# A change to a kernel

A Trainium2 kernel in raw Bass. Each change is traced through the code before it is run; then its result is given, and at the end why.

## The inputs

From the reference program:

~~~python
kernel_name = 'mk_adaln_d2_jaxref_r8_d7e0b1'
~~~

The reference program's inputs, by name, type and shape:

~~~text
L0_attn_x: float32 [1, 2048, 128]
L0_attn_W_q: float32 [128, 128]
L0_attn_W_dkv: float32 [128, 32]
L0_attn_W_uk: float32 [32, 128]
L0_attn_W_uv: float32 [32, 128]
L0_attn_W_o: float32 [128, 128]
L0_attn_ln_gamma: float32 [32]
L0_attn_ln_beta: float32 [32]
L0_ffn_Wr: float32 [8, 128]
L0_ffn_W1: float32 [8, 128, 512]
L0_ffn_W2: float32 [8, 512, 128]
L0_c: float32 [1, 128]
L0_wmod: float32 [128, 768]
L1_attn_Wq: float32 [16, 8, 8]
L1_attn_Wk: float32 [16, 8, 8]
L1_attn_Wv: float32 [16, 8, 8]
L1_attn_Wo: float32 [128, 128]
L1_ffn_gate_w: float32 [8, 128]
L1_ffn_expert_gate: float32 [8, 352, 128]
L1_ffn_expert_up: float32 [8, 352, 128]
L1_ffn_expert_down: float32 [8, 128, 352]
L1_ffn_shared_gate: float32 [352, 128]
L1_ffn_shared_up: float32 [352, 128]
L1_ffn_shared_down: float32 [128, 352]
L1_c: float32 [1, 128]
L1_wmod: float32 [128, 768]
~~~

## The kernel

This version passes the check below. Parts that the changes do not touch are left out, as marked.

~~~python
import numpy as np
import concourse.bass as bass
from concourse import mybir
from concourse.alu_op_type import AluOpType as ALU
from contextlib import ExitStack
F32 = mybir.dt.float32
BF = mybir.dt.bfloat16
U32 = mybir.dt.uint32
I32 = mybir.dt.int32
ACT = mybir.ActivationFunctionType
AX = mybir.AxisListType
P = 128
T = 2048
D = 128
H, HD = 16, 8
TILES = T // P
CH = 512
NC4 = T // CH
TPC = CH // P
# ... lines 20 to 25 stand in the diff
GH = 4
NG = H // GH
SHIFT0 = 96
MXBUF = 3
RTILES1 = 2 * T // P + E8 - 1
SLOTS = RTILES1 + 1
ROWS1 = SLOTS * P
F16 = mybir.dt.float16
C_ID, C_MN, C_MT, C_UP, C_BD, C_I8, C_IT, C_TH, C_IL, C_TK, C_TR, C_RS, C_IH, C_W = 0, 128, 256, 384, 512, 640, 648, 688, 704, 832, 864, 904, 1032, 1072
# ... lines 35 to 52 left out
def schedule():
# ... lines 54 to 71 left out
    while k < len(base) or s < NST or norms:
        b = len(rot) % MXBUF
        if norms and norms[0][0] <= pe or (k == len(base) and s == NST):
            _, kind, x = norms.pop(0)
# ... lines 76 to 133 left out
ORDER, ROT, _ = schedule()
# ... lines 135 to 137 left out
class Count:
    def __init__(self, sem):
        self.sem, self.value = sem, 0
# ... lines 141 to 143 left out
def open_first(nc, m, dram):
    with ExitStack() as ctx:
        sb = lambda n, s, d=F32: ctx.enter_context(nc.sbuf_tensor(n, s, d))
        free_q, free_k = (t[1][:].bitcast(F32).rearrange("p j t -> p (j t)") for t in (m.QS, m.KS))
        xn, hT = free_q[:, 0:T].rearrange("p (b d) -> p b d", d=D), free_q[:, T:2 * T]
# ... lines 149 to 156 left out
        ln = LayerNorm(nc, ctx, m, 0, xn)
        parts, bank = m.parts, m.bank
# ... lines 159 to 163 left out
        silu_done, bc_done, cols_ready, rows_ready, rows_out = (m.sem(n) for n in ("silu_done", "bc_done", "cols_ready", "rows_ready", "rows_out"))
        gates, modc_ready, weights_ready = Count(m.sem("gates_chain")), Count(m.sem("modc_ready")), m.sem("weights_ready")
# ... lines 166 to 181 left out
        with nc.Block() as block:
            @block.sync
            def _(sp):
# ... lines 185 to 211 left out
            def _(pe):
                def turn(c):
                    if c >= 2:
                        pe.wait_ge(ht_ready, c - 1)
                    ln.wait_chunk(pe, c)
                    for t4 in range(TPC):
                        mm = pe.transpose(bank[1 + c % 2][:, t4 * P:(t4 + 1) * P], xn[:, c * TPC + t4], m.consts[:, C_ID:C_ID + P])
                    mm.then_inc(turned, 1)
# ... lines 220 to 284 left out
            def _(act):
# ... lines 286 to 298 left out
                def split(n):
                    hi(n)
                    if n:
                        mid(n - 1)
# ... lines 303 to 452 left out
class LayerNorm:
    def __init__(self, nc, ctx, m, n, xn):
        self.xn, self.taken = xn, 0
        self.roots = (0, NC4, NC4 + 1, 2 * NC4 + 1)[n]
        sb = lambda name, s: ctx.enter_context(nc.sbuf_tensor(f"{name}_ln{n}", s, F32))
        self.m, self.base = m, n * NC4
        self.st, self.mv = sb("st", [P, TILES, 6]), sb("mv", [P, TILES, 2])
        self.a, self.root, self.y, self.t, self.shift = (sb(k, [P, TILES]) for k in "a root y t shift".split())
        self.chain, self.var_ready, self.root_done, self.xn_ready = m.ln_chain, m.sem("ln_var"), m.sem("ln_root"), m.sem("ln_xn")
        self.shift_ready, self.shifts = m.sem("ln_shift"), n // 2 * NC4
# ... lines 463 to 495 left out
def open_second(nc, m, dram):
    with ExitStack() as ctx:
        sb = lambda name, s, d=F32: ctx.enter_context(nc.sbuf_tensor(f"{name}_pj1", s, d))
        hT, xn, got = sb("hT", [P, T]), sb("xn", [P, TILES, D]), sb("got", [P, TILES, 2, D])
        res = [sb(f"res{i}", [P, CH]) for i in range(2)]
        ln = LayerNorm(nc, ctx, m, 2, xn)
        parts, bank = m.parts, m.bank
# ... lines 503 to 505 left out
        turned, ht_ready, v_ready, v_out, proj_ready, hi_done, r_done, mid_done, lo_done = (m.sem("pj1_" + k) for k in names)
# ... lines 507 to 510 left out
            def _(sp):
                load_rows(sp, m, 0, dram, got)
                clear_shift(sp, m, dram, 0, m.sem("first_in0"))
                for c in range(2):
                    for i in range(2):
                        sp.wait_ge(lo_done, 2 * c + i + 1)
                        store(sp, m, 1, dram, i, cols(c), m.sem(f"stored{c}"))
                    if c == 0:
                        sp.wait_ge(m.sem("stored0"), 16 * 3)
                        load_q(sp, m, 1, dram, 0, cols(0), m.sem("first_in0"))
                        load_k(sp, m, 1, dram, 0, cols(0), m.sem("first_in0"))
                for i in range(2):
                    sp.wait_ge(lo_done, NS - 1 + i)
                    store(sp, m, 1, dram, i, slice(T // 2, T), m.sem("stored2"))
            @block.tensor
            def _(pe):
                def turn(c):
                    ln.wait_chunk(pe, c)
                    if c >= 2:
                        pe.wait_ge(ht_ready, c - 1)
                    for t4 in range(TPC):
                        mm = pe.transpose(bank[c % 2][:, t4 * P:(t4 + 1) * P], xn[:, c * TPC + t4], m.consts[:, C_ID:C_ID + P])
                    mm.then_inc(turned, 1)
# ... lines 534 to 615 left out
            def _(g):
                for n, (i, c) in enumerate(steps):
                    g.wait_ge(mid_done, n + 1)
                    g.tensor_tensor(parts[i][:, 2, cols(c)], res[n % 2][:], parts[i][:, 1, cols(c)], ALU.subtract).then_inc(lo_done, 1)
# ... lines 620 to 623 left out
def store(sp, m, L, dram, i, cols, done):
    dst = bass.AP(dram[f"{('q_parts', 'k_parts')[i]}{L}"].tensor, cols.start, [[T, P], [P * T, 3], [1, cols.stop - cols.start]])
    sp.dma_start(dst, m.parts[i][:, :, cols]).then_inc(done, 16)
# ... lines 627 to 673 left out
def attention(nc, m, L, dram, weight_loads, ln):
    with ExitStack() as ctx:
        sb = lambda name, s, d=F32: ctx.enter_context(nc.sbuf_tensor(f"{name}_at{L}", s, d))
# ... lines 677 to 704 left out
        with nc.Block() as block:
            @block.sync
            def _(sp):
# ... lines 708 to 726 left out
            def _(g):
# ... lines 728 to 752 left out
            def _(pe):
# ... lines 754 to 826 left out
                for item in ORDER:
# ... lines 828 to 831 left out
                    else:
                        _, s, half = item
# ... lines 834 to 838 left out
            def _(act):
# ... lines 840 to 844 left out
                for s, (g, Q, kb) in enumerate(STEPS):
                    off = step_off(s)
                    act.wait_ge(av_done, SB + s + 1)
                    for half in range(2):
                        act.wait_ge(st_ready[half], SB + s + 1)
                        act.activation(probs[:, s % 2, 2 * half:2 * half + 2, off:CH], st[half][:, :, off:CH], ACT.Exp,
                                       scale=SCALE).then_inc(exp_done[half], 1)
# ... lines 852 to 855 left out
            def _(v):
                if L == 0:
                    v.sem_inc(mx_free, MXBUF)
                for k, (kind, x) in enumerate(ROT):
# ... lines 860 to 879 left out
                    elif kind == "turn":
                        if x >= 4:
                            v.wait_ge(shift_set[x % 4], 16 * (L * (NU // 4) + x // 4))
                        v.tensor_copy(shrow[:, x % 4, :], buf[:].bitcast(BF)[0:2 * GH, 0:CH]).then_inc(shift_row, 1)
# ... lines 884 to 887 left out
                    elif kind == "out":
                        xs = m.x[:, x * TPC:(x + 1) * TPC].rearrange("p b d -> p (b d)")
                        v.tensor_tensor(xs, xs, buf[:], ALU.add).then_inc(mx_free, 1)
                        v.wait_ge(mx_free, RB + k + 1 + MXBUF)
                        ln.stats(v, x)
                    else:
                        g, Q = UNITS[x]
                        sums = buf[:].rearrange("p (q j c) -> p q j c", j=GH, c=32)
                        v.reciprocal(rec[:, x % 2], sums[:, :, :, HD]).then_inc(rec_ready, 1)
# ... lines 897 to 903 stand in the diff
        S3 = [P, TILES, E8]
        eq, cand, sel2 = (sb(k, S3) for k in "eq cand sel2".split())
        m1, m2, ix, sm, dif, ex = (sb(k, [P, TILES]) for k in "m1 m2 ix sm dif ex".split())
        both, run, based, rank = sb("both", [P, E8, TILES]), sb("run", [P, E8, TILES]), sb("based", [P, E8, TILES]), sb("rank", S3)
# ... lines 908 to 916 left out
        reach, zero8, ones = sb("reach", [P, 40]), sb("zero8", [P, P]), sb("ones", [P, P])
        xn = m.rows[:]
        ln.xn = xn
        lo_ready, hi_ready, found_ready = (m.sem("rt_" + n) for n in "lo hi found".split())
        grid = sb("grid", [P, 40, E8])
        turned, ht_ready, logits_ready, counted = (m.sem("rt_" + n) for n in "turned ht logits counted".split())
# ... lines 923 to 931 left out
        with nc.Block() as block:
            @block.sync
            def _(sp):
                for c in range(NC4):
                    ln.wait_chunk(sp, c)
                    sp.dma_start(dram[f"table{L}"].rearrange("(b p) d -> p b d", p=P)[:, c * TPC:(c + 1) * TPC],
                                 m.rows[:, c * TPC:(c + 1) * TPC]).then_inc(m.sem("rt_stored"), 16)
            @block.tensor
            def _(pe):
                def turn(c):
                    ln.wait_chunk(pe, c)
                    for t4 in range(TPC):
                        mm = pe.transpose(m.bank[c][:, t4 * P:(t4 + 1) * P], xn[:, c * TPC + t4], C[:, C_ID:C_ID + P])
                    mm.then_inc(turned, 1)
                turn(0)
                for c in range(NC4):
                    if c + 1 < NC4:
                        turn(c + 1)
                    pe.wait_ge(ht_ready, s4 + c + 1)
                    for b in range(c * TPC, (c + 1) * TPC):
                        mm = pe.matmul(m.bank[4][:, b * E8:(b + 1) * E8], hT[:, b * P:(b + 1) * P], m.wr[L], start=True, stop=True)
                mm.then_inc(logits_ready, 1)
                if shared:
                    shared.products(pe, 0, 2)
# ... lines 956 to 977 stand in the diff
                for c in range(NC4):
                    act.wait_ge(turned, s4 + c + 1)
                    act.activation(hT[:, c * CH:(c + 1) * CH], m.bank[c][:], ACT.Identity, bias=m.modc[:, 4 * L + 2:4 * L + 3],
                                   scale=m.modc[:, 4 * L + 3:4 * L + 4]).then_inc(ht_ready, 1)
                act.wait_ge(exp_in, L + 1)
                if L == 0:
                    act.activation(ex[:], dif[:], ACT.Exp).then_inc(exp_out, 1)
                else:
                    act.activation(f2(shifted[:]), f2(shifted[:]), ACT.Exp)
# ... lines 987 to 992 stand in the diff
                for c in range(NC4):
                    ln.normalise(v, c)
                v.memset(ones[:], 1.).then_inc(both_ready, 1)
                v.memset(zero8[:], 0.).then_inc(k.sem, 1)
                v.tensor_copy(m.iota[:], C[:, C_IL:C_IL + P]).then_inc(k.sem, 1)
                own = lambda n=1: v.wait_ge(k.sem, k.next(n))
                own(2)
                v.wait_ge(logits_ready, L + 1)
                for src, top, oh in ((val, m1, oh1), (sel2[:], m2, oh2)):
                    v.tensor_reduce(top[:], src, AX.X, ALU.max).then_inc(k.sem, 1)
# ... lines 1003 to 1005 left out
                    v.tensor_tensor(cand[:], eq[:], iota, ALU.mult).then_inc(k.sem, 1)
                    own()
                    v.tensor_reduce(ix[:], cand[:], AX.X, ALU.min).then_inc(k.sem, 1)
# ... lines 1009 to 1038 left out
                v.tensor_tensor(rank[:], total[:].rearrange("p e b -> p b e"), counts[:, 0:P].rearrange("p (e b) -> p b e", b=TILES), ALU.add).then_inc(k.sem, 1)
                own()
                v.tensor_tensor(ranked[:].rearrange("p i b e -> p i (b e)"), ohs[:].rearrange("p i b e -> p i (b e)"),
                                f2(rank[:]).unsqueeze(1).to_broadcast([P, 2, P]), ALU.mult).then_inc(k.sem, 1)
                own()
                v.tensor_reduce(slot[:], ranked[:].rearrange("p i b e -> p (i b) e"), AX.X, ALU.add).then_inc(k.sem, 1)
# ... lines 1045 to 1052 left out
                own()
                S32 = [P, 2 * TILES, SLOTS]
                v.tensor_tensor(is_hi[:], C[:, C_IH:C_IH + SLOTS].unsqueeze(1).to_broadcast(S32), hi[:].unsqueeze(2).to_broadcast(S32),
                                ALU.is_equal).then_inc(hi_ready, 1)
                for t in range(2 * TILES):
# ... lines 1058 to 1063 stand in the diff
                v.scalar_tensor_tensor(empty[:], found[0], 0., C[:, C_TR:C_TR + SLOTS], ALU.is_equal, ALU.mult).then_inc(k.sem, 1)
                own(2)
                v.scalar_tensor_tensor(row[:], found[0], 2., second[:], ALU.mult, ALU.add).then_inc(k.sem, 1)
                own()
                v.scalar_tensor_tensor(m.dest[:], row[:], -2., empty[:], ALU.add, ALU.add).then_inc(m.sem("rt_dest"), 1)
                v.wait_ge(exp_out, L + 1)
                if L == 0:
                    v.tensor_scalar(sm[:], ex[:], 1., None, ALU.add).then_inc(k.sem, 1)
                    own()
                else:
                    v.tensor_reduce(sm[:], shifted[:], AX.X, ALU.add).then_inc(k.sem, 1)
                    own()
                    v.tensor_scalar(sm[:], sm[:], 1e-20, 1., ALU.mult, ALU.add).then_inc(k.sem, 1)
                    own()
                    v.tensor_tensor(sm[:], sm[:], ex[:], ALU.add).then_inc(k.sem, 1)
                    own()
                    v.tensor_tensor(grid[:], C[:, C_IT:C_IT + 40].unsqueeze(2).to_broadcast([P, 40, E8]),
                                    texp[:].unsqueeze(1).to_broadcast([P, 40, E8]), ALU.is_ge).then_inc(k.sem, 1)
# ... lines 1082 to 1105 stand in the diff
    g.indirect_dma_start(out=dram[f"eo{L}"], out_offset=bass.IndirectOffsetOnAxis(ap=m.dest[:, n:n + 1], axis=0),
                         in_=rows, in_offset=None).then_inc(done, 16)
class SharedExpert:
    BANKS = (7, 6, 0, 2)
    def __init__(self, m, gw, uw, dw):
        self.m, self.gw, self.uw, self.dw = m, gw, uw, dw
        free = [q[:].bitcast(F32).rearrange("p j t -> p (j t)") for q in (m.QS[0], m.QS[1], m.KS[0])]
        place = lambda k: free[k // 8][:, k % 8 * CH:(k % 8 + 1) * CH]
        self.hid, self.up = [place(2 * n) for n in range(3 * NC4)], [place(2 * n + 1) for n in range(3 * NC4)]
        (self.gu_ready, self.act_out, self.hid_ready, self.down_ready, self.x_done, self.folded) = (
            m.sem("sh_" + n) for n in "gu act_out hid down x folded".split())
    def products(self, pe, first, last):
        m, S = self.m, E8
        for n in range(first, last):
            c, f = divmod(n, 3)
            o, w = BLOCKS1[f]
            if n >= 2:
                pe.wait_ge(self.act_out, 2 * (n - 1))
            for z, wt in enumerate((self.gw, self.uw)):
                mm = pe.matmul(m.bank[2 * (n % 2) + z][0:w], wt[:, S, o:o + w], m.hT[:, c * CH:(c + 1) * CH], start=True, stop=True)
            mm.then_inc(self.gu_ready, 1)
    def down(self, pe, c):
        m, S = self.m, E8
        pe.wait_ge(self.folded, 1)
        pe.wait_ge(self.hid_ready, 3 * c + 3)
        if c >= 2:
            pe.wait_ge(self.act_out, 2 * (9 + c))
        for t4 in range(TPC):
            for f, (o, w) in enumerate(BLOCKS1):
                mm = pe.matmul(m.bank[self.BANKS[c]][:, t4 * P:(t4 + 1) * P], self.hid[3 * c + f][0:w, t4 * P:(t4 + 1) * P],
                               self.dw[0:w, S, f], start=f == 0, stop=f == 2)
        mm.then_inc(self.down_ready, 1)
    def on_act(self, act):
        for n in range(3 * NC4):
            w = BLOCKS1[n % 3][1]
            act.wait_ge(self.gu_ready, n + 1)
            act.activation(self.hid[n][0:w], self.m.bank[2 * (n % 2)][0:w], ACT.Silu).then_inc(self.act_out, 1)
            act.copy(self.up[n][0:w], self.m.bank[2 * (n % 2) + 1][0:w]).then_inc(self.act_out, 1)
# ... lines 1144 to 1357 stand in the diff
        added, written = m.sem("cb_added"), m.sem("cb_written")
        with nc.Block() as block:
            @block.vector
            def _(v):
                for c in range(NC4):
                    add_rows(v, m, 1, c, got)
            @block.scalar
            def _(act):
                for c in range(NC4):
                    scale_rows(act, m, 1, c, got)
            @block.sync
            def _(sp):
                load_rows(sp, m, 1, dram, got)
                for c in range(NC4):
                    sp.wait_ge(added, (TPC + 1) * (NC4 + c + 1))
                    sp.dma_start(out[0].rearrange("(b p) d -> p b d", p=P)[:, c * TPC:(c + 1) * TPC], m.x[:, c * TPC:(c + 1) * TPC]).then_inc(written, 16)
                sp.wait_ge(written, 16 * NC4)
class Memory:
    def __init__(self, nc, ctx):
        sb = lambda n, s, d=F32: ctx.enter_context(nc.sbuf_tensor(n, s, d))
        self.sems = {}
        self.new_sem = lambda n: ctx.enter_context(nc.semaphore(n))
        self.x, self.vall = sb("x", [P, TILES, D]), sb("vall", [P, TILES, D])
# ... lines 1381 to 1387 stand in the diff
        o = 0
        for name, w in PACK:
            at[name], o = self.pack[:, o:o + w], o + w
        self.consts, self.wq, self.wdkv = at["consts"], at["wq0"], at["wdkv"]
# ... lines 1392 to 1396 left out
        self.modc, self.gates = sb("modc", [P, 8]), sb("gates", [P, 4, D])
        self.iota = sb("iota", [P, P], F16)
        self.token, self.dest, self.share = sb("token", [P, SLOTS], U32), sb("dest", [P, SLOTS], U32), sb("share", [P, 2, TILES])
        self.tile_expert = sb("tile_expert", [P, 40], I32)
# ... lines 1401 to 1403 left out
        self.bank = [self.st[0][:, 0], self.st[0][:, 1], self.st[1][:, 0], self.st[1][:, 1]] + [b[:] for b in self.mxb] + [self.avb[:]]
        self.ln_chain, self.pj_chain, self.rt_chain = (Count(self.sem(n)) for n in ("ln_chain", "pj_chain", "rt_chain"))
        self.weights_total = 0
    def sem(self, name):
        if name not in self.sems:
            self.sems[name] = self.new_sem(name)
        return self.sems[name]
def adaln_two_layers(nc, *aps):
    dram = dict(zip(INPUTS, aps))
    out = aps[-1]
    for L in range(2):
# ... lines 1415 to 1417 left out
        dram[f"eo{L}"] = nc.dram_tensor(f"eo{L}", [2 * T + (0, ROWS1)[L], D], F32).ap()
    with ExitStack() as ctx:
        m = Memory(nc, ctx)
        open_first(nc, m, dram)
        for L in range(2):
            if L:
                open_second(nc, m, dram)
            with ExitStack() as wctx:
                if L == 0:
                    w1 = m.weights[:, 0:E8 * FF0].rearrange("p (e f) -> p e f", f=FF0)
                    w2 = m.weights[:, E8 * FF0:2 * E8 * FF0].rearrange("p (k d) -> p k d", d=D)
# ... lines 1429 to 1436 stand in the diff
                m.weights_total += len(weight_loads)
                ln = LayerNorm(nc, wctx, m, 2 * L + 1, None)
# ... lines 1439 to 1451 stand in the diff
    a = {k: np.asarray(v) for k, v in i.items()}
    q = np.arange(P)
    consts = np.zeros((P, C_W), np.float32)
    consts[:, C_ID:C_ID + P] = np.eye(P)
    consts[:, C_MN:C_MN + P] = np.where(q[None, :] <= q[:, None], 0, NEG)
# ... lines 1457 to 1465 left out
    consts[:, C_TK:C_TK + 2 * TILES] = np.tile(P * np.arange(TILES), 2)[None, :] + q[:, None] + 1
    consts[:, C_TR:C_TR + SLOTS] = 2 * T + 2 + P * np.arange(SLOTS)[None, :] + q[:, None]
    half = HD // 2
    inv = (np.float32(1.0) / np.float32(10000.0) ** (np.arange(half, dtype=np.float32) / np.float32(half))).astype(np.float32)
    ang = (np.arange(T, dtype=np.float32)[None, :] * inv[:, None]).astype(np.float32)
    ones = np.zeros((2 * GH, GH, T), np.dtype("bfloat16"))
    for j in range(GH):
        ones[2 * j:2 * j + 2, j] = 1
# ... lines 1474 to 1480 stand in the diff
    return {
        "x": a["L0_attn_x"][0], "cos": by_row(np.cos(ang)), "sin": by_row(np.sin(ang)),
        "zo": ones, "zrow": np.zeros((2 * GH, T), np.dtype("bfloat16")),
        "mod": np.concatenate([a["L0_c"].T, a["L1_c"].T, a["L0_wmod"], a["L1_wmod"]], 1),
# ... lines 1485 to 1490 left out
def kernel(**inputs):
# ... lines 1492 to 1496 left out
    for name in INPUTS:
        a = np.ascontiguousarray(laid[name])
        arrays[f"in_{name}_dram"] = a
        args.append(nc.dram_tensor(f"in_{name}_dram", a.shape, mybir.dt.from_np(a.dtype), kind="ExternalInput").ap())
    args.append(nc.dram_tensor("out_0_dram", (1, T, D), F32, kind="ExternalOutput").ap())
# ... lines 1502 to 1504 left out
~~~

## The check

Each version is built for the chip and then run in the instruction-level simulator with its race detector on. The run must end, and the outputs must be finite and agree with the reference within bounds. A version can fail by a data race, a semaphore race, a deadlock, NaN or inf, wrong values, a read of memory that it has not written, or a refusal by the build. The simulator fills memory that was never written with NaN and refuses most reads of bytes that still belong to an earlier tile.

## Change 1, to the kernel above

~~~diff
--- before.py
+++ after.py
@@ -20,6 +20,9 @@
 LAT = 32
 E8 = 8
 FF0, FF1 = 512, 352
+FB0, FB1 = FF0 // P, 3
+FP1 = FB1 * P
+TAKEN1 = 12
 EPS = 1e-5
 NEG = -1e30
 SCALE = float(1 / np.sqrt(np.float32(HD)))
@@ -897,7 +900,7 @@
                         v.wait_ge(rec_ready, UB + x + 1)
                         v.tensor_tensor(att[:, TPC * Q:TPC * Q + TPC, GH * g:GH * g + GH], sums[:, :, :, 0:HD],
                                         rec[:, x % 2].unsqueeze(3).to_broadcast([P, TPC, GH, HD]), ALU.mult).then_inc(mx_free, 1)
-def route(nc, m, L, dram, ln, shared=None):
+def route(nc, m, L, dram, ln, experts, shared=None):
     with ExitStack() as ctx:
         sb = lambda name, s, d=F32: ctx.enter_context(nc.sbuf_tensor(f"{name}_rt{L}", s, d))
         hT = m.hT
@@ -956,22 +959,27 @@
                 pe.wait_ge(both_ready, 2 * L + 2)
                 pe.matmul(counts[:, 0:P], C[:, C_UP:C_UP + P], f2(both[:]), start=True, stop=True)
                 pe.matmul(counts[:, P:2 * P], ones[:], f2(both[:]), start=True, stop=True).then_inc(counted, 1)
-                if shared:
-                    shared.products(pe, 2, 7)
-                pe.wait_ge(hi_ready, L + 1)
-                for t8 in range(4):
-                    if shared:
-                        shared.products(pe, 7 + t8, 8 + t8)
+                def inverse(t8):
                     pe.wait_ge(lo_ready, L * 4 + t8 + 1)
                     for t in range(8 * t8, 8 * t8 + 8):
                         mm = pe.matmul(found[0], told[:, t], is_hi[:, t], start=t == 0, stop=t == 2 * TILES - 1, skip_group_check=True)
                         if t >= TILES:
                             mm = pe.matmul(found[1], told[:, t], is_hi[:, t], start=t == TILES, stop=t == 2 * TILES - 1, skip_group_check=True)
-                mm.then_inc(found_ready, 1)
+                    return mm
                 if shared:
-                    shared.products(pe, 11, 12)
+                    shared.products(pe, 2, 6)
+                pe.wait_ge(hi_ready, L + 1)
+                inverse(0)
+                if shared:
+                    shared.products(pe, 6, 7)
+                inverse(1)
+                inverse(2)
+                inverse(3).then_inc(found_ready, 1)
+                if shared:
+                    shared.products(pe, 7, 12)
                     for c in range(NC4):
                         shared.down(pe, c)
+                experts.on_tensor(pe)
             @block.scalar
             def _(act):
                 ln.take_root(act)
@@ -987,6 +995,7 @@
                     act.activation(ex[:], dif[:], ACT.Exp).then_inc(exp_out, 1)
                 if shared:
                     shared.on_act(act)
+                experts.on_act(act)
             @block.vector
             def _(v):
                 ln.invert(v)
@@ -1058,6 +1067,8 @@
                     ins = v.tensor_scalar(told[:, t], m.iota[:], lo[:, t:t + 1], C[:, C_TK + t:C_TK + t + 1], ALU.is_equal, ALU.mult)
                     if t % 8 == 7:
                         ins.then_inc(lo_ready, 1)
+                if shared:
+                    shared.hidden(v, 0, 6)
                 v.wait_ge(found_ready, L + 1)
                 v.tensor_scalar(m.token[:], found[0], -1., 0., ALU.add, ALU.max).then_inc(token_ready, 1)
                 v.tensor_scalar(second[:], found[1], 0., None, ALU.is_gt).then_inc(k.sem, 1)
@@ -1082,24 +1093,24 @@
                     own()
                     v.tensor_reduce(reach[:], grid[:], AX.X, ALU.add).then_inc(k.sem, 1)
                     own()
-                    v.tensor_scalar(m.tile_expert[:], reach[:], float(E8 - 1), None, ALU.min).then_inc(k.sem, 1)
-                    own()
+                    v.tensor_scalar(m.tile_expert[:], reach[:], float(E8 - 1), None, ALU.min).then_inc(m.sem("rt_experts"), 1)
                 v.reciprocal(m.share[:, 0], sm[:]).then_inc(k.sem, 1)
                 own()
                 v.tensor_tensor(m.share[:, 1], ex[:], m.share[:, 0], ALU.mult).then_inc(k.sem, 1)
                 own()
                 if shared:
-                    shared.on_vector(v)
+                    shared.hidden(v, 6, 3 * NC4)
+                    shared.add(v)
+                experts.on_vector(v)
             @block.gpsimd
             def _(g):
                 if shared:
                     shared.on_pool(g)
                 g.wait_ge(m.sem("rt_stored"), 16 * NC4 * (L + 1))
                 g.wait_ge(token_ready, L + 1)
-                for n in range(TPC):
-                    take(g, m, L, dram, n)
+                experts.on_pool(g)
 def take(g, m, L, dram, n):
-    e, t4 = (n % 4, 0) if L else (n // TPC % 4, n % TPC)
+    e, t4 = (n % TAKEN1, 0) if L else (n // TPC % 4, n % TPC)
     g.indirect_dma_start(out=m.got[e][:, t4], out_offset=None, in_=dram[f"table{L}"],
                          in_offset=bass.IndirectOffsetOnAxis(ap=m.token[:, n:n + 1], axis=0)).then_inc(m.sem(f"f{L}_taken{e}"), 16)
 def put(g, m, L, dram, n, rows, done):
@@ -1144,214 +1155,183 @@
     def on_pool(self, g):
         down = self.dw[:, E8]
         g.tensor_tensor(down, down, self.m.gates[:, 3:4, :].to_broadcast([P, 3, D]), ALU.mult).then_inc(self.folded, 1)
-    def on_vector(self, v):
-        for n in range(3 * NC4):
+    def hidden(self, v, first, last):
+        for n in range(first, last):
             w = BLOCKS1[n % 3][1]
             v.wait_ge(self.act_out, 2 * n + 2)
             v.tensor_tensor(self.hid[n][0:w], self.hid[n][0:w], self.up[n][0:w], ALU.mult).then_inc(self.hid_ready, 1)
+    def add(self, v):
         for c in range(NC4):
             v.wait_ge(self.down_ready, c + 1)
             xs = self.m.x[:, c * TPC:(c + 1) * TPC].rearrange("p b d -> p (b d)")
             v.tensor_tensor(xs, xs, self.m.bank[self.BANKS[c]], ALU.add).then_inc(self.x_done, 1)
             v.wait_ge(self.x_done, c + 1)
-def experts0(nc, m, dram, w1, w2):
-    with ExitStack() as ctx:
-        sb = lambda name, s, d=F32: ctx.enter_context(nc.sbuf_tensor(f"{name}_f0", s, d))
-        rows = m.got
-        hT = [sb(f"hTf{i}", [P, CH]) for i in range(2)]
-        hid = [sb(f"hid{i}", [P, TPC, CH]) for i in range(2)]
-        eo = [sb(f"eo{i}", [P, TPC, D]) for i in range(4)]
-        taken, stored = [m.sem(f"f0_taken{i}") for i in range(4)], [m.sem(f"f0_stored{i}") for i in range(4)]
-        turned, ht_ready, up_ready, hid_ready, down_ready, eo_ready = (m.sem("f0_" + n) for n in "turned ht up hid down eo".split())
-        FB = FF0 // P
-        bank = m.bank
-        with nc.Block() as block:
-            @block.gpsimd
-            def _(g):
-                def take_expert(e):
-                    if e >= 4:
-                        g.wait_ge(turned, e - 3)
-                    for t4 in range(TPC):
-                        take(g, m, 0, dram, e * TPC + t4)
-                for e in range(1, 4):
-                    take_expert(e)
-                g.wait_ge(m.sem("rt_dest"), 1)
-                for e in range(E8):
-                    for t4 in range(TPC):
-                        g.wait_ge(eo_ready, e * TPC + t4 + 1)
-                        put(g, m, 0, dram, e * TPC + t4, eo[e % 4][:, t4], stored[e % 4])
-                    if e + 4 < E8:
-                        take_expert(e + 4)
-                for i in range(4):
-                    g.wait_ge(stored[i], 16 * TPC * E8 // 4)
-            @block.tensor
-            def _(pe):
-                def turn(e):
-                    pe.wait_ge(taken[e % 4], 16 * TPC * (e // 4 + 1))
-                    for t4 in range(TPC):
-                        mm = pe.transpose(bank[e % 2][:, t4 * P:(t4 + 1) * P], rows[e % 4][:, t4], m.consts[:, C_ID:C_ID + P])
-                    mm.then_inc(turned, 1)
-                turn(0)
-                for e in range(E8):
-                    pe.wait_ge(ht_ready, e + 1)
-                    for f in range(FB):
-                        if e:
-                            pe.wait_ge(hid_ready, (e - 1) * FB + f + 1)
-                        pe.matmul(bank[2 + f][:], w1[:, e, f * P:(f + 1) * P], hT[e % 2][:], start=True, stop=True).then_inc(up_ready, 1)
-                    if e + 1 < E8:
-                        turn(e + 1)
-                    if e >= 2:
-                        pe.wait_ge(eo_ready, (e - 1) * TPC)
-                    for t4 in range(TPC):
-                        for f in range(FB):
-                            if t4 == 0:
-                                pe.wait_ge(hid_ready, e * FB + f + 1)
-                            mm = pe.matmul(bank[6 + e % 2][:, t4 * P:(t4 + 1) * P], hid[e % 2][:, f, t4 * P:(t4 + 1) * P], w2[:, e * FB + f],
-                                           start=f == 0, stop=f == FB - 1)
-                    mm.then_inc(down_ready, 1)
-            @block.scalar
-            def _(act):
-                def modulate(e):
-                    act.wait_ge(turned, e + 1)
-                    act.activation(hT[e % 2][:], bank[e % 2][:], ACT.Identity, bias=m.modc[:, 2:3], scale=m.modc[:, 3:4]).then_inc(ht_ready, 1)
-                modulate(0)
-                for e in range(E8):
-                    for f in range(FB):
-                        if e >= 2 and f == 0:
-                            act.wait_ge(down_ready, e - 1)
-                        act.wait_ge(up_ready, e * FB + f + 1)
-                        act.activation(hid[e % 2][:, f], bank[2 + f][:], ACT.Gelu).then_inc(hid_ready, 1)
-                    if e + 1 < E8:
-                        modulate(e + 1)
-            @block.vector
-            def _(v):
-                for e in range(E8):
-                    if e >= 4:
-                        v.wait_ge(stored[e % 4], 16 * TPC * (e // 4))
-                    v.wait_ge(down_ready, e + 1)
-                    for t4 in range(TPC):
-                        v.tensor_tensor(eo[e % 4][:, t4], bank[6 + e % 2][:, t4 * P:(t4 + 1) * P], m.gates[:, 1], ALU.mult).then_inc(eo_ready, 1)
+class Experts0:
+    def __init__(self, nc, ctx, m, dram, w1, w2):
+        sb = lambda n, s, d=F32: ctx.enter_context(nc.sbuf_tensor(f"{n}_f0", s, d))
+        self.m, self.dram, self.w1, self.w2, self.rows = m, dram, w1, w2, m.got
+        self.hT = [m.vall[:, 4 * i:4 * i + 4].rearrange("p b d -> p (b d)") for i in range(2)]
+        self.hid = [sb(f"hid{i}", [P, TPC, CH]) for i in range(2)]
+        self.eo = [m.hT[:, i * CH:(i + 1) * CH].rearrange("p (b d) -> p b d", d=D) for i in range(4)]
+        self.taken, self.stored = [m.sem(f"f0_taken{i}") for i in range(4)], [m.sem(f"f0_stored{i}") for i in range(4)]
+        (self.turned, self.ht_ready, self.up_ready, self.hid_ready, self.down_ready, self.eo_ready) = (
+            m.sem("f0_" + n) for n in "turned ht up hid down eo".split())
+    def on_pool(self, g):
+        def take_expert(e):
+            if e >= 4:
+                g.wait_ge(self.turned, e - 3)
+            for t4 in range(TPC):
+                take(g, self.m, 0, self.dram, e * TPC + t4)
+        for e in range(4):
+            take_expert(e)
+        g.wait_ge(self.m.sem("rt_dest"), 1)
+        for e in range(E8):
+            for t4 in range(TPC):
+                g.wait_ge(self.eo_ready, e * TPC + t4 + 1)
+                put(g, self.m, 0, self.dram, e * TPC + t4, self.eo[e % 4][:, t4], self.stored[e % 4])
+            if e + 4 < E8:
+                take_expert(e + 4)
+        for i in range(4):
+            g.wait_ge(self.stored[i], 16 * TPC * E8 // 4)
+    def on_tensor(self, pe):
+        m, bank, rows, hT, hid = self.m, self.m.bank, self.rows, self.hT, self.hid
+        def turn(e):
+            pe.wait_ge(self.taken[e % 4], 16 * TPC * (e // 4 + 1))
+            for t4 in range(TPC):
+                mm = pe.transpose(bank[e % 2][:, t4 * P:(t4 + 1) * P], rows[e % 4][:, t4], m.consts[:, C_ID:C_ID + P])
+            mm.then_inc(self.turned, 1)
+        turn(0)
+        for e in range(E8):
+            pe.wait_ge(self.ht_ready, e + 1)
+            for f in range(FB0):
+                if e:
+                    pe.wait_ge(self.hid_ready, (e - 1) * FB0 + f + 1)
+                pe.matmul(bank[2 + f][:], self.w1[:, e, f * P:(f + 1) * P], hT[e % 2][:], start=True, stop=True).then_inc(self.up_ready, 1)
+            if e + 1 < E8:
+                turn(e + 1)
+            if e >= 2:
+                pe.wait_ge(self.eo_ready, (e - 1) * TPC)
+            elif e == 0:
+                pe.wait_ge(m.sem("rt_dest"), 1)
+            for t4 in range(TPC):
+                for f in range(FB0):
+                    if t4 == 0:
+                        pe.wait_ge(self.hid_ready, e * FB0 + f + 1)
+                    mm = pe.matmul(bank[6 + e % 2][:, t4 * P:(t4 + 1) * P], hid[e % 2][:, f, t4 * P:(t4 + 1) * P], self.w2[:, e * FB0 + f],
+                                   start=f == 0, stop=f == FB0 - 1)
+            mm.then_inc(self.down_ready, 1)
+    def on_act(self, act):
+        m, bank, hT, hid = self.m, self.m.bank, self.hT, self.hid
+        def modulate(e):
+            act.wait_ge(self.turned, e + 1)
+            act.activation(hT[e % 2][:], bank[e % 2][:], ACT.Identity, bias=m.modc[:, 2:3], scale=m.modc[:, 3:4]).then_inc(self.ht_ready, 1)
+        modulate(0)
+        for e in range(E8):
+            for f in range(FB0):
+                if e >= 2 and f == 0:
+                    act.wait_ge(self.down_ready, e - 1)
+                act.wait_ge(self.up_ready, e * FB0 + f + 1)
+                act.activation(hid[e % 2][:, f], bank[2 + f][:], ACT.Gelu).then_inc(self.hid_ready, 1)
+            if e + 1 < E8:
+                modulate(e + 1)
+    def on_vector(self, v):
+        for e in range(E8):
+            if e >= 4:
+                v.wait_ge(self.stored[e % 4], 16 * TPC * (e // 4))
+            v.wait_ge(self.down_ready, e + 1)
+            for t4 in range(TPC):
+                v.tensor_tensor(self.eo[e % 4][:, t4], self.m.bank[6 + e % 2][:, t4 * P:(t4 + 1) * P], self.m.gates[:, 1],
+                                ALU.mult).then_inc(self.eo_ready, 1)
 BLOCKS1 = [(0, P), (P, P), (2 * P, FF1 - 2 * P)]
-def experts1(nc, m, dram, gw, uw, dw):
-    with ExitStack() as ctx:
-        sb = lambda name, s, d=F32: ctx.enter_context(nc.sbuf_tensor(f"{name}_f1", s, d))
-        rows = [r[:, 0] for r in m.got]
-        hT = [sb(f"hTt{i}", [P, P]) for i in range(2)]
-        sg = [sb(f"sg{i}", [P, FF1]) for i in range(2)]
-        hid = [sb(f"hid{i}", [P, FF1]) for i in range(2)]
-        hidT = [sb(f"hidT{i}", [P, 3, P]) for i in range(2)]
-        eo = [sb(f"eo{i}", [P, D]) for i in range(4)]
-        taken, stored = [m.sem(f"f1_taken{i}") for i in range(4)], [m.sem(f"f1_stored{i}") for i in range(4)]
-        (turned, ht_ready, gu_ready, silu_done, hid_ready, hid_turned, hidT_ready, down_ready, eo_ready) = (
-            m.sem("f1_" + n) for n in "turned ht gu silu hid hid_turned hidT down eo".split())
-        G, U, X, O = m.bank[0:2], m.bank[2:4], m.bank[4:6], m.bank[6:8]
-        N, ident = RTILES1, m.consts[:, C_ID:C_ID + P]
-        Q4 = ROWS1 // P // 4
-        with nc.Block() as block:
-            @block.gpsimd
-            def _(g):
-                g.wait_ge(m.sem("rt_dest"), 2)
-                for n in range(4, N + 7):
-                    if n < N:
-                        g.wait_ge(turned, n - 3)
-                        take(g, m, 1, dram, n)
-                    if n >= 7:
-                        g.wait_ge(eo_ready, n - 6)
-                        put(g, m, 1, dram, n - 7, eo[(n - 7) % 4][:], stored[(n - 7) % 4])
-                for z in range(4):
-                    g.wait_ge(stored[z], 16 * len(range(z, N, 4)))
-            @block.tensor
-            def _(pe):
-                expert = lambda n: pe.value_load(m.tile_expert[0:1, bass.ds(n, 1)], min_val=0, max_val=E8 - 1)
-                def turn(z, q):
-                    pe.wait_ge(taken[z], 16 * (q + 1))
-                    pe.transpose(X[z % 2][:, 0:P], rows[z], ident).then_inc(turned, 1)
-                def gate_up(n, z):
-                    e = expert(n)
-                    pe.wait_ge(ht_ready, n + 1)
-                    pe.matmul(G[z % 2][:, 0:FF1], hT[z % 2][:], gw[:, bass.ds(e, 1), :], start=True, stop=True)
-                    pe.matmul(U[z % 2][:, 0:FF1], hT[z % 2][:], uw[:, bass.ds(e, 1), :], start=True, stop=True).then_inc(gu_ready, 1)
-                def turn_hidden(n, z, later=True):
-                    if later:
-                        pe.wait_ge(ht_ready, n + 3)
-                    pe.wait_ge(hid_ready, n + 1)
-                    for f, (o, w) in enumerate(BLOCKS1):
-                        mm = pe.transpose(X[z % 2][0:w, (f + 1) * P:(f + 2) * P], hid[z % 2][:, o:o + w], ident)
-                    mm.then_inc(hid_turned, 1)
-                def down(n, z, reused=True):
-                    e = expert(n)
-                    if reused:
-                        pe.wait_ge(eo_ready, n - 1)
-                    pe.wait_ge(hidT_ready, n + 1)
-                    for f, (o, w) in enumerate(BLOCKS1):
-                        mm = pe.matmul(O[z % 2][:, 0:P], hidT[z % 2][0:w, f], dw[0:w, bass.ds(e, 1), f], start=f == 0, stop=f == 2)
-                    mm.then_inc(down_ready, 1)
-                turn(0, 0)
-                turn(1, 0)
-                gate_up(0, 0)
-                for n in range(1, 5):
-                    turn((n + 1) % 4, (n + 1) // 4)
-                    gate_up(n, n % 4)
-                    turn_hidden(n - 1, (n - 1) % 4)
-                    if n >= 2:
-                        down(n - 2, (n - 2) % 4, n >= 4)
-                with pe.Fori(1, Q4 - 1) as i:
-                    for z in range(1, 5):
-                        turn((z + 1) % 4, i + (z + 1) // 4)
-                        gate_up(4 * i + z, z % 4)
-                        turn_hidden(4 * i + z - 1, (z - 1) % 4)
-                        down(4 * i + z - 2, (z - 2) % 4)
-                for n in range(4 * Q4 - 3, N):
-                    if n + 1 < N:
-                        turn((n + 1) % 4, (n + 1) // 4)
-                    gate_up(n, n % 4)
-                    turn_hidden(n - 1, (n - 1) % 4, n + 1 < N)
-                    down(n - 2, (n - 2) % 4)
-                turn_hidden(N - 1, (N - 1) % 4, False)
-                down(N - 2, (N - 2) % 4)
-                down(N - 1, (N - 1) % 4)
-            @block.scalar
-            def _(act):
-                def modulate(n, z):
-                    act.wait_ge(turned, n + 1)
-                    act.activation(hT[z % 2][:], X[z % 2][:, 0:P], ACT.Identity, bias=m.modc[:, 6:7], scale=m.modc[:, 7:8]).then_inc(ht_ready, 1)
-                def silu(n, z, reused=True):
-                    if reused:
-                        act.wait_ge(hid_ready, n - 1)
-                    act.wait_ge(gu_ready, n + 1)
-                    act.activation(sg[z % 2][:], G[z % 2][:, 0:FF1], ACT.Silu).then_inc(silu_done, 1)
-                modulate(0, 0)
-                for n in range(4):
-                    modulate(n + 1, n + 1)
-                    silu(n, n, n >= 2)
-                with act.Fori(1, Q4 - 1) as i:
-                    for z in range(4):
-                        modulate(4 * i + z + 1, z + 1)
-                        silu(4 * i + z, z)
-                for n in range(4 * Q4 - 4, N):
-                    if n + 1 < N:
-                        modulate(n + 1, n + 1)
-                    silu(n, n)
-            @block.vector
-            def _(v):
-                def hidden(n):
-                    v.wait_ge(silu_done, n + 1)
-                    v.tensor_tensor(hid[n % 2][:], U[n % 2][:, 0:FF1], sg[n % 2][:], ALU.mult).then_inc(hid_ready, 1)
-                def hidden_turned(n):
-                    v.wait_ge(hid_turned, n + 1)
-                    v.tensor_copy(hidT[n % 2][:], X[n % 2][:, P:4 * P].rearrange("p (f t) -> p f t", t=P)).then_inc(hidT_ready, 1)
-                def finish(n):
-                    if n >= 4:
-                        v.wait_ge(stored[n % 4], 16 * (n // 4))
-                    v.wait_ge(down_ready, n + 1)
-                    v.tensor_tensor(eo[n % 4][:], O[n % 2][:, 0:P], m.gates[:, 3], ALU.mult).then_inc(eo_ready, 1)
-                for n in range(N + 2):
-                    if n < N:
-                        hidden(n)
-                    if 1 <= n <= N:
-                        hidden_turned(n - 1)
-                    if n >= 2:
-                        finish(n - 2)
+class Experts1:
+    def __init__(self, nc, ctx, m, dram, gw, uw, dw):
+        sb = lambda n, s, d=F32: ctx.enter_context(nc.sbuf_tensor(f"{n}_f1", s, d))
+        self.m, self.dram, self.gw, self.uw, self.dw, self.rows = m, dram, gw, uw, dw, [r[:, 0] for r in m.got]
+        self.hT, self.sg, self.hid = ([sb(f"{k}{i}", [P, w]) for i in range(2)] for k, w in (("hTt", P), ("sg", FP1), ("hidt", FP1)))
+        self.eo = [sb(f"eo{i}", [P, D]) for i in range(4)]
+        self.taken, self.stored = [m.sem(f"f1_taken{i}") for i in range(TAKEN1)], [m.sem(f"f1_stored{i}") for i in range(4)]
+        (self.turned, self.ht_ready, self.gu_ready, self.silu_done, self.hid_ready, self.down_ready, self.eo_ready) = (
+            m.sem("f1_" + n) for n in "turned ht gu silu hid down eo".split())
+        self.G, self.U, self.X, self.O = m.bank[0:2], m.bank[2:4], m.bank[4:6], m.bank[6:8]
+    def on_pool(self, g):
+        def store(n):
+            g.wait_ge(self.eo_ready, n + 1)
+            put(g, self.m, 1, self.dram, n, self.eo[n % 4][:], self.stored[n % 4])
+        for n in range(TAKEN1):
+            take(g, self.m, 1, self.dram, n)
+        g.wait_ge(self.m.sem("rt_dest"), 2)
+        for n in range(RTILES1):
+            if n + TAKEN1 < RTILES1:
+                g.wait_ge(self.turned, n + 1)
+                take(g, self.m, 1, self.dram, n + TAKEN1)
+            store(n)
+        for z in range(4):
+            g.wait_ge(self.stored[z], 16 * len(range(z, RTILES1, 4)))
+    def on_tensor(self, pe):
+        m, ident = self.m, self.m.consts[:, C_ID:C_ID + P]
+        def turn(n):
+            pe.wait_ge(self.taken[n % TAKEN1], 16 * (n // TAKEN1 + 1))
+            if n >= 2:
+                pe.wait_ge(self.ht_ready, n - 1)
+            pe.transpose(self.X[n % 2][:, 0:P], self.rows[n % TAKEN1], ident).then_inc(self.turned, 1)
+        def gate_up(n, e):
+            if n < 2:
+                pe.wait_ge(m.sem("sh_x"), NC4)
+            else:
+                pe.wait_ge(self.hid_ready, n - 1)
+            pe.wait_ge(self.ht_ready, n + 1)
+            for bank, wt in ((self.G, self.gw), (self.U, self.uw)):
+                for f in range(FB1):
+                    mm = pe.matmul(bank[n % 2][:, f * P:(f + 1) * P], wt[:, bass.ds(e, 1), f * P:(f + 1) * P], self.hT[n % 2][:], start=True, stop=True)
+            mm.then_inc(self.gu_ready, 1)
+        def down(n, e):
+            if n >= 2:
+                pe.wait_ge(self.eo_ready, n - 1)
+            pe.wait_ge(self.hid_ready, n + 1)
+            for f in range(FB1):
+                mm = pe.matmul(self.O[n % 2][:, 0:P], self.hid[n % 2][:, f * P:(f + 1) * P], self.dw[:, bass.ds(e, 1), f], start=f == 0, stop=f == FB1 - 1)
+            mm.then_inc(self.down_ready, 1)
+        turn(0)
+        before = None
+        for n in range(RTILES1):
+            if n + 1 < RTILES1:
+                turn(n + 1)
+            if n == 0:
+                pe.wait_ge(m.sem("rt_experts"), 1)
+            e = pe.value_load(m.tile_expert[0:1, n:n + 1], min_val=0, max_val=E8 - 1)
+            gate_up(n, e)
+            if n:
+                down(n - 1, before)
+            before = e
+        down(RTILES1 - 1, before)
+    def on_act(self, act):
+        m = self.m
+        def modulate(n):
+            act.wait_ge(self.turned, n + 1)
+            if n >= 2:
+                act.wait_ge(self.gu_ready, n - 1)
+            act.activation(self.hT[n % 2][:], self.X[n % 2][:, 0:P], ACT.Identity, bias=m.modc[:, 6:7], scale=m.modc[:, 7:8]).then_inc(self.ht_ready, 1)
+        modulate(0)
+        for n in range(RTILES1):
+            if n + 1 < RTILES1:
+                modulate(n + 1)
+            if n >= 2:
+                act.wait_ge(self.hid_ready, n - 1)
+            act.wait_ge(self.gu_ready, n + 1)
+            act.activation(self.sg[n % 2][:], self.G[n % 2][:, 0:FP1], ACT.Silu).then_inc(self.silu_done, 1)
+    def on_vector(self, v):
+        for n in range(RTILES1 + 1):
+            if n < RTILES1:
+                if n >= 2:
+                    v.wait_ge(self.down_ready, n - 1)
+                v.wait_ge(self.silu_done, n + 1)
+                v.tensor_tensor(self.hid[n % 2][:], self.U[n % 2][:, 0:FP1], self.sg[n % 2][:], ALU.mult).then_inc(self.hid_ready, 1)
+            if n:
+                k = n - 1
+                if k >= 4:
+                    v.wait_ge(self.stored[k % 4], 16 * (k // 4))
+                v.wait_ge(self.down_ready, k + 1)
+                v.tensor_tensor(self.eo[k % 4][:], self.O[k % 2][:, 0:P], self.m.gates[:, 3], ALU.mult).then_inc(self.eo_ready, 1)
 def combine(nc, m, dram, out):
     with ExitStack() as ctx:
         got = ctx.enter_context(nc.sbuf_tensor("got_cb", [P, TILES, 2, D], F32))
@@ -1381,7 +1361,7 @@
         self.QS = [sb(f"qs{p}", [P, GH, T], BF) for p in range(2)]
         self.KS = [sb(f"ks{p}", [P, GH, T], BF) for p in range(2)]
         self.VS = [sb(f"vs{p}", [P, TILES, GH, 32]) for p in range(2)]
-        self.weights = sb("weights", [P, max(2 * E8 * FF0, (E8 + 1) * (2 * FF1 + 3 * D))])
+        self.weights = sb("weights", [P, max(2 * E8 * FF0, (E8 + 1) * (2 * FP1 + 3 * D))])
         self.parts = [self.weights[:, 3 * i * T // 2:3 * (i + 1) * T // 2].bitcast(BF).rearrange("p (a t) -> p a t", a=3) for i in range(2)]
         self.pack, self.lpack = sb("pack_sb", [P, W_PACK]), sb("lpack_sb", [LAT, 2 * D + 2])
         at = {}
@@ -1429,8 +1409,8 @@
                     weight_loads = [(w1[:, e], dram["w1"][e]) for e in range(E8)] + [
                         (w2[:, 4 * e:4 * e + 4], dram["w2"][e].rearrange("(k p) d -> p k d", p=P)) for e in range(E8)]
                 else:
-                    n1 = (E8 + 1) * FF1
-                    gw, uw = (m.weights[:, i * n1:(i + 1) * n1].rearrange("p (e f) -> p e f", f=FF1) for i in range(2))
+                    n1 = (E8 + 1) * FP1
+                    gw, uw = (m.weights[:, i * n1:(i + 1) * n1].rearrange("p (e f) -> p e f", f=FP1) for i in range(2))
                     dw = m.weights[:, 2 * n1:2 * n1 + (E8 + 1) * 3 * D].rearrange("p (e k d) -> p e k d", k=3, d=D)
                     weight_loads = [(dst[:, 3 * z:3 * z + 3], dram[key][:, 3 * z:3 * z + 3])
                                     for z in range(3) for dst, key in ((gw, "gw"), (uw, "uw"), (dw, "dw"))]
@@ -1439,13 +1419,11 @@
                 attention(nc, m, L, dram, weight_loads, ln)
                 m.hT = wctx.enter_context(nc.sbuf_tensor(f"hT{L}", [P, T], F32))
                 m.rows = wctx.enter_context(nc.sbuf_tensor(f"rows{L}", [P, TILES, D], F32))
-                m.got = [wctx.enter_context(nc.sbuf_tensor(f"taken{L}_{z}", [P, TPC, D], F32)) for z in range(4)]
+                m.got = [wctx.enter_context(nc.sbuf_tensor(f"taken{L}_{z}", [P, (TPC, 1)[L], D], F32)) for z in range((4, TAKEN1)[L])]
                 if L == 0:
-                    route(nc, m, L, dram, ln)
-                    experts0(nc, m, dram, w1, w2)
+                    route(nc, m, L, dram, ln, Experts0(nc, wctx, m, dram, w1, w2))
                 else:
-                    route(nc, m, L, dram, ln, SharedExpert(m, gw, uw, dw))
-                    experts1(nc, m, dram, gw, uw, dw)
+                    route(nc, m, L, dram, ln, Experts1(nc, wctx, m, dram, gw, uw, dw), SharedExpert(m, gw, uw, dw))
         combine(nc, m, dram, out)
 INPUTS = ["x", "mod", "pack", "lpack", "cos", "sin", "zo", "zrow", "w1", "w2", "gw", "uw", "dw"]
 def layout(i):
@@ -1474,7 +1452,7 @@
     dw = np.zeros((E8 + 1, 3 * P, D), np.float32)
     dw[:E8, :FF1] = a["L1_ffn_expert_down"].transpose(0, 2, 1)
     dw[E8, :FF1] = a["L1_ffn_shared_down"].T
-    both = lambda e, s: np.concatenate([a[e], a[s][None]]).transpose(2, 0, 1)
+    both = lambda e, s: np.pad(np.concatenate([a[e], a[s][None]]).transpose(2, 0, 1), ((0, 0), (0, 0), (0, FP1 - FF1)))
     heads = [a[f"L1_attn_{n}"].reshape(P, HD) for n in ("Wq", "Wk", "Wv")]
     by_row = lambda t: np.tile(np.repeat(t.astype(np.float32), H, 0), (2, 1))
     by_element = lambda w: w.reshape(-1, H, HD).transpose(0, 2, 1).reshape(-1, P)
~~~

### Trace

1. Hunks in order.
   - New constants FB0=4, FB1=3, FP1=384, TAKEN1=12.
   - `route` takes `experts`.
   - Tensor queue: the `found` matmuls become `inverse(t8)`, interleaved differently with `shared.products`; `experts.on_tensor` is appended.
   - Scalar queue: `experts.on_act` is appended.
   - Vector queue: `shared.hidden(v, 0, 6)` now precedes `v.wait_ge(found_ready, L + 1)`; `hidden(6, 12)`, `add` and `experts.on_vector` close it. `tile_expert` increments `rt_experts`.
   - Pool queue: `experts.on_pool`.
   - `take` rotates over 12 buffers in layer 1.
   - `Experts0`/`Experts1` replace separate blocks. Experts0 `hT` sits in `m.vall` and `eo` in `m.hT`. The Experts1 hidden state is produced already transposed.
   - Weights grow to 384-wide experts, `m.got` is resized, and the host pads `gw`/`uw`.

2. Padded weights. RTILES1 = 32+7 = 39 and SLOTS = 40. The third block of `gate_up` reads columns 256:384 of a 384-wide expert. `np.pad(..., (0, FP1 - FF1))` puts zeros in 352:384. `dw` is built by `np.zeros((E8 + 1, 3 * P, D))`, so rows 352:384 are zero too. Silu(0)·0 = 0 meets zero rows: values hold and no NaN arises. `weights` grows from 9·1088 = 9792 to 9·1152 = 10368 floats, 2304 bytes per partition. Route's allocations are partly left out, so no space total can be formed.

3. Does moving `hidden(0, 6)` earlier deadlock? It waits for `act_out` up to 12, needing products 0..5 and the scalar engine. The tensor queue issues `products(2, 6)` before `hi_ready`, so product 5 needs only `act_out` 8. The scalar queue must pass `exp_in`, whose increment is not printed. The old queue ran `products(2, 7)` ahead of the matmuls that raise `found_ready`, and product 2 already needed `act_out` 2. The old `exp_in` increment therefore had to precede the vector's `found_ready` wait, and the printed lines between `hi_ready` and that wait do not hold it. It precedes `hidden`, so no cycle forms.

4. Layer 1 tensor queue after the inverse: `inverse(3).then_inc(found_ready, 1)`, `products(7, 12)`, then `down(0..3)`. Products 7..11 wait for `act_out` 12..20, which only the tensor and scalar engines drive. `down(0)` waits for `folded` 1 (Pool's first instruction) and `hid_ready` 3, then writes `BANKS[0]`=7. `down(1)` waits for `hid_ready` 6 and writes bank 6. `down(2)` needs `hid_ready` 9.

5. Which vector work now precedes `hid_ready` 3 and 6? Formerly `shared.on_vector(v)` came after `token`, `second`, `empty` and `row`, so `hid_ready` 3 also meant that `found` had been read. Now six increments come from `shared.hidden(v, 0, 6)` before `v.wait_ge(found_ready, L + 1)`. Both down waits can be met before the vector engine reads `found`. No other wait in `down(0)` or `down(1)` follows those reads: `folded` is Pool's.

6. Where is `found`? Its definition is left out, so bank numbers have to be reasoned from use. The eight entries of `m.bank` are all eight 2 KiB banks. Old `products(7 + t8, 8 + t8)` wrote banks 0..3 with `start=True` between the accumulating matmuls. The Trainium skill's PSUM page says a `first_mm` matmul clears the written bits of the whole bank in its quadrants. Banks 0..3 thus cannot hold `found` in a passing kernel, leaving 4..7.

7. If either half of `found` is in 6 or 7, layer 1 has `down(0)` or `down(1)` writing that bank while `second`, `empty` and `row` read it, with nothing ordering them. Tensor-queue order does put `found_ready` before `down`, but that orders only the matmuls that wrote `found`, not the vector reads.

8. Could `found` lie only in 4 or 5? Layer 0 `Experts0.on_tensor` then decides. Its up matmuls write `bank[2 + f]`, so 2..5, waiting for `ht_ready` 1. That follows `turn(0)`, hence the takes and `token_ready`. `token_ready` covers only the `token` read of `found[0]`; `second`, `empty` and `row` come later on the vector queue. Bank 4 or 5 would be overwritten unordered with them. The new `pe.wait_ge(m.sem("rt_dest"), 1)` stands only before bank 6, pointing to 6/7 as the home. Every placement left leaves an unordered pair.

9. Remaining places in layer 0. Logits in bank 4 are reduced on the vector queue ahead of `token_ready`, so the up write to bank 4 is ordered after those reads. `eo` overwrites `m.hT` after `down_ready`, and the tensor queue read `hT` before `logits_ready`, which the vector waited for. Expert 4's rows reuse waits for `turned` 1.

10. Experts1 trips.
   - n=0: `gate_up` waits for `sh_x` 4, so banks 0 and 2 have been drained by `add`.
   - n=2: `hid_ready` 1 frees G[0] and U[0]; `modulate(2)` waits for `gu_ready` 1 before rewriting hT[0]; the vector's hid[0] waits for `down_ready` 1, raised in trip 1.
   - n=20: `eo_ready` 18 is asked by `down(19)`, meaning tile 17 has left bank 7.
   - n=38: row buffer 38%12=2 needs 16·4=64; takes 2, 14, 26 and 38 give 64. Pool's take of 38 waits for `turned` 27, meaning tile 26 was read.
   `eo[k%4]` waits for its store. These chains close.

11. `rt_experts` replaces `own()` after `tile_expert`; the tensor engine waits for 1 before the first `value_load`, and the next vector instruction reads `sm`, not that tile. Nothing fails here.

12. Forecast: the fault is the early `hid_ready` count, which lets the shared down matmuls write banks 7 and 6 while `found` is still unread. It is a missing order on every schedule, though the five products in between make a physical overlap less likely. A detector working from semaphore order should report a data race in PSUM; the unseen bank assignment is the remaining doubt, and step 8 narrows it.

Verdict before the run: it fails with a data race (chance of passing: 9 in 100).

### Result

The version was refused by the build.

~~~text
AssertionError: a register-held lhsT / LDWEIGHTS address is not supported with float32 operands
  line 942, in route: @block.tensor
  line 982, in _: experts.on_tensor(pe)
  line 1302, in on_tensor: gate_up(n, e)
  line 1285, in gate_up: mm = pe.matmul(bank[n % 2][:, f * P:(f + 1) * P], wt[:, bass.ds(e, 1), f * P:(f + 1) * P], self.hT[n % 2][:], start=True, stop=True)
~~~

## Trying a fix

The message refuses a register-held lhsT with float32 operands; lines 982, 1302 and 1285 lead to `gate_up`. There `e` comes from `value_load`, and change 1 put `wt[:, bass.ds(e, 1), f * P:(f + 1) * P]` in the stationary place. Before it, the static `hT` was stationary and the weights moved. With the operands kept float32, the repair must make that address static again or move the weights. Staging copies would need a register-held read on another engine, so the moving form is chosen: the hidden rows are transposed before `down`, whose `dw` already moves. Step 5 also holds: `hid_ready` 3 and 6 no longer follow the reads of `found`, likely in banks 6 and 7. `SharedExpert.down` therefore waits for `rt_dest` 2. No other printed matmul has a register-held lhsT.

~~~diff
--- before.py
+++ after.py
@@ -1139,4 +1139,5 @@
         m, S = self.m, E8
         pe.wait_ge(self.folded, 1)
+        pe.wait_ge(m.sem("rt_dest"), 2)
         pe.wait_ge(self.hid_ready, 3 * c + 3)
         if c >= 2:
@@ -1253,4 +1254,6 @@
         (self.turned, self.ht_ready, self.gu_ready, self.silu_done, self.hid_ready, self.down_ready, self.eo_ready) = (
             m.sem("f1_" + n) for n in "turned ht gu silu hid down eo".split())
+        self.hid_turned, self.hidT_ready = m.sem("f1_hid_turned"), m.sem("f1_hidT")
+        self.hidT = [m.vall[:, 3 * i:3 * i + 3] for i in range(2)]
         self.G, self.U, self.X, self.O = m.bank[0:2], m.bank[2:4], m.bank[4:6], m.bank[6:8]
     def on_pool(self, g):
@@ -1282,13 +1285,17 @@
             pe.wait_ge(self.ht_ready, n + 1)
             for bank, wt in ((self.G, self.gw), (self.U, self.uw)):
-                for f in range(FB1):
-                    mm = pe.matmul(bank[n % 2][:, f * P:(f + 1) * P], wt[:, bass.ds(e, 1), f * P:(f + 1) * P], self.hT[n % 2][:], start=True, stop=True)
+                mm = pe.matmul(bank[n % 2][:, 0:FP1], self.hT[n % 2][:], wt[:, bass.ds(e, 1), :], start=True, stop=True)
             mm.then_inc(self.gu_ready, 1)
         def down(n, e):
             if n >= 2:
                 pe.wait_ge(self.eo_ready, n - 1)
+            pe.wait_ge(self.ht_ready, min(n + 3, RTILES1))
             pe.wait_ge(self.hid_ready, n + 1)
             for f in range(FB1):
-                mm = pe.matmul(self.O[n % 2][:, 0:P], self.hid[n % 2][:, f * P:(f + 1) * P], self.dw[:, bass.ds(e, 1), f], start=f == 0, stop=f == FB1 - 1)
+                mm = pe.transpose(self.X[n % 2][:, (f + 1) * P:(f + 2) * P], self.hid[n % 2][:, f * P:(f + 1) * P], ident)
+            mm.then_inc(self.hid_turned, 1)
+            pe.wait_ge(self.hidT_ready, n + 1)
+            for f in range(FB1):
+                mm = pe.matmul(self.O[n % 2][:, 0:P], self.hidT[n % 2][:, f], self.dw[:, bass.ds(e, 1), f], start=f == 0, stop=f == FB1 - 1)
             mm.then_inc(self.down_ready, 1)
         turn(0)
@@ -1329,4 +1336,6 @@
             if n:
                 k = n - 1
+                v.wait_ge(self.hid_turned, k + 1)
+                v.tensor_copy(self.hidT[k % 2], self.X[k % 2][:, P:4 * P].rearrange("p (f t) -> p f t", t=P)).then_inc(self.hidT_ready, 1)
                 if k >= 4:
                     v.wait_ge(self.stored[k % 4], 16 * (k // 4))
~~~

Every printed lhsT is static now, and the moving form passed before. The transposes wait for `ht_ready` up to 39, the copy for `hid_turned`, and `down` for `hidT_ready`; no wait closes a cycle. `hidT` takes 768 floats of `m.vall`, likely idle by the time Experts1 writes it, so no space is added. Two semaphores are new. The 39 unrolled `value_load` calls may exhaust registers, and the refusal hid everything later, including races in layer 0. Chance of passing: 66 in 100.

The patched version passed the check.

The run confirms that the weights may move at a register-held address, and it bears out the 384-column form and the added waits together; the patched version was not run on a chip. The patch cures the fault. It gives up the hidden state produced already transposed, and the tensor queue now waits inside `down` for the vector's copy of the same tile. That `found` lies in banks 6 and 7 and that `m.vall` is idle were guesses at left-out lines, and no run tested the `rt_dest` wait alone.

## Why change 1 failed

The rule is the builder's: a matmul's lhsT, the stationary operand, must have a fixed address when its operands are float32. It comes from the message. `self.weights` is created by `sb`, whose default dtype is F32, so `gw` and `uw` fall under it. Before the change `gw[:, bass.ds(e, 1), :]` was the moving operand and `hT[z % 2][:]` the stationary one, which kept the same register-indexed weights within the rule.

On a chip. The build refuses this version, so no program exists and nothing reaches a chip.

The trace in hindsight. No step asked whether the operands of `gate_up` are legal. Step 2 took up its columns only for the zero padding, and step 10 followed its semaphores. The diff showed the swap: every register-indexed slice in a matmul of the old `experts1` was the moving operand, and each lhsT was a fixed buffer. That, with F32 weights, marked the new form as one that no printed line of the passing kernel had used, though the wording of the rule is printed only in the message.

Step 12 and the verdict forecast a data race, while the build refused the version. Step 6's reason excludes banks 0 to 3 for `found[0]`, but only banks 0 and 1 for `found[1]`: it starts in `inverse(2)`'s range, and only old product 10, into banks 0 and 1, fell inside its accumulation. Banks 2 and 3 drop out for another reason, old product 11, which would have written them with nothing ordering it after the read of `found[1]`.

Steps 5 to 8 named a second fault, `down(0)` and `down(1)` possibly overwriting `found` before the vector reads end. No run showed it, since a build refusal comes before any race. In the patched version `pe.wait_ge(m.sem("rt_dest"), 2)` waits for the write of `m.dest`, which follows those reads. The pass therefore neither proves nor refutes the race in the version without that wait, and which banks hold `found` stays unseen.

To carry over. When a change swaps the two inputs of a matmul, check which side a register-held `bass.ds` address lands on: this builder refuses it as lhsT with float32 operands, while the passing kernel uses it as the moving operand.
